# A change to a kernel

A Trainium2 kernel in Tile for eight cores. Each change is traced through the code before it is run; then its result is given, and at the end why.

## The inputs

From the reference program:

~~~python
kernel_name = 'mk_conv_preact_d2_conv_nchw768_32eb48'
~~~

The reference program's inputs, by name, type and shape, before any split over the cores:

~~~text
x: bfloat16 [2, 768, 64, 64]
L0_conv_in_proj_w: bfloat16 [1536, 768]
L0_conv_conv_w: bfloat16 [1536, 1, 3, 3]
L0_conv_conv_b: bfloat16 [1536]
L0_conv_x_proj_w: bfloat16 [56, 1536]
L0_conv_dt_w: bfloat16 [1, 1536, 48]
L0_conv_dt_b: bfloat16 [1, 1536]
L0_conv_A_log: bfloat16 [1, 1536, 4]
L0_conv_D_param: bfloat16 [1, 1536]
L0_conv_ln_g: bfloat16 [1536]
L0_conv_ln_b: bfloat16 [1536]
L0_conv_out_proj_w: bfloat16 [768, 1536]
L1_conv_W_qkv: bfloat16 [768, 768]
L1_conv_W_out: bfloat16 [768, 768]
L1_conv_temp: bfloat16 [12, 1]
~~~

## The kernel

This version passes the check below. Lines that stand in the diff are not repeated here, as marked.

~~~python
import concourse.bass as bass
import concourse.tile as tile
from concourse import mybir
from contextlib import ExitStack
BF = mybir.dt.bfloat16
F32 = mybir.dt.float32
AF = mybir.ActivationFunctionType
ALU = mybir.AluOpType
AX = mybir.AxisListType
# ... lines 10 to 22 stand in the diff
        "L0_conv_in_proj_w": (q, None),
        "L0_conv_conv_w": (q, None, None, None),
        "L0_conv_conv_b": (q,),
        "L0_conv_x_proj_w": (None, q),
        "L0_conv_dt_w": (None, q, None),
        "L0_conv_dt_b": (None, q),
        "L0_conv_A_log": (None, q, None),
        "L0_conv_D_param": (None, q),
    }
def kernel(tc: tile.TileContext, ins: dict, outs: list) -> None:
    with tc.manual_schedule(engines={ET.PE, ET.Activation, ET.DVE, ET.Pool, ET.SP}):
        body(tc, ins, outs)
def body(tc, ins, outs):
    nc = tc.nc
    PE, V, S, P, SY = nc.tensor, nc.vector, nc.scalar, nc.gpsimd, nc.sync
    x = ins["x"].rearrange("b c h w -> b c (h w)")
    out = outs[0].rearrange("b c h w -> b c (h w)")
    def gather(dst, src, repeat, kind="repeat"):
        with tc.collective(replica_groups=G8, shared_outs=[dst], sems=1) as cc:
            (recv,) = cc.sems
            inc = cc.remote_dma_broadcast_einops(dst, src, remote_sem=recv, **{kind: repeat})
            cc.wait_inc(recv, inc, acquire=[dst])
    es = ExitStack()
    cst = es.enter_context(tc.tile_pool(name="cst", bufs=1))
    wrk = es.enter_context(tc.tile_pool(name="wrk", bufs=2))
    drm = es.enter_context(tc.tile_pool(name="drm", bufs=2, space=bass.MemoryType.DRAM))
    pp = es.enter_context(tc.psum_pool(name="pp", bufs=2))
    def psum(tag, shape=(128, H), dtype=F32):
# ... lines 51 to 59 stand in the diff
            SY.dma_start(out=xt[b][:, 3 * h:3 * h + 3], in_=xk[b, :, 3 * h:3 * h + 3, bass.ds(pid_sy * H, H)])
    def small(shape, src, name, dtype=BF):
        t = cst.tile(shape, dtype, name=name)
        S.dma_start(out=t[:], in_=src)
        return t
    with nc.allow_non_contiguous_dma("small parameter loads"):
        cw_b = small([128, 3, 9], ins["L0_conv_conv_w"].rearrange("(j p) o a b -> p j (o a b)", p=128), "cw_b")
        cb_b = small([128, 3], ins["L0_conv_conv_b"].rearrange("(j p) -> p j", p=128), "cb_b")
        xpw = small([56, 384], ins["L0_conv_x_proj_w"][:, :], "xpw")
        dtw = small([128, 3, 48], ins["L0_conv_dt_w"].rearrange("o (j p) r -> p (o j) r", p=128), "dtw")
        dtb_b = small([128, 3], ins["L0_conv_dt_b"].rearrange("o (j p) -> p (o j)", p=128), "dtb_b")
        al_b = small([128, 3, 4], ins["L0_conv_A_log"].rearrange("o (j p) n -> p (o j) n", p=128), "al_b")
        dp_b = small([128, 3], ins["L0_conv_D_param"].rearrange("o (j p) -> p (o j)", p=128), "dp_b")
        tp_b = small([128, 12], ins["L1_conv_temp"].rearrange("h o -> (h o)").partition_broadcast(128), "tp_b")
    SY.dma_start(out=inw[:], in_=ins["L0_conv_in_proj_w"].rearrange("(j p) c -> p j c", p=128))
    xc = {}
    def load_x(c):
# ... lines 77 to 95 stand in the diff
    pid_t = PE.partition_id()
    bt4 = PE.snap((pid_t // 4) * 4)
    ident = cst.tile([128, 128], BF, name="ident")
    identf = cst.tile([128, 128], F32, name="identf")
    for t in (ident, identf):
        P.memset(t[:], 1.0)
        P.affine_select(out=t[:], in_=t[:], compare_op=ALU.is_equal, fill=0.0, base=0,
                        pattern=[[-1, 128]], channel_multiplier=1)
    def band(shape, pattern, cm, width, val, name, dtype=F32, pool=None):
        t = pool[0].tile(shape, dtype, name=name, **pool[1]) if pool else cst.tile(shape, dtype, name=name)
        P.memset(t[:], val)
        P.affine_select(out=t[:], in_=t[:], compare_op=ALU.is_ge, fill=0.0, base=0,
                        pattern=pattern, channel_multiplier=cm)
        P.affine_select(out=t[:], in_=t[:], compare_op=ALU.is_ge, fill=0.0, base=width - 1,
                        pattern=[[-a, n] for a, n in pattern], channel_multiplier=-cm)
        return t
    eg = band([128, 6, 32], [[128, 6], [-24, 32]], 1, 24, 1.0 / 192.0, "eg")
    egt = band([32, 768], [[1, 768]], -24, 24, 1.0, "egt")
    ones_b = cst.tile([128, 1], BF, name="ones_b")
    P.memset(ones_b[:], 1.0)
    nhalf = cst.tile([128, 4], F32, name="nhalf")
    P.memset(nhalf[:], -0.5)
    def group_affine(mva, n, name):
        st = cst.tile([128, 6, n, 2], F32, name=name + "_s")
        V.tensor_reduce(st[:].rearrange("p k b s -> p (k b s)"), mva[:].rearrange("p r f -> p f r"), AX.X, ALU.add)
        g_ps = psum("ms", [32, n, 2])
        for k in range(6):
            PE.matmul(g_ps[:], eg[:, k, :], st[:, k], start=(k == 0), stop=(k == 5))
        g = cst.tile([32, n, 2], F32, name=name + "_g")
        V.tensor_copy(g[:], g_ps[:])
        v = cst.tile([32, n], F32, name=name + "_v")
        V.tensor_tensor(v[:], g[:, :, 0], g[:, :, 0], ALU.mult)
        V.tensor_tensor(v[:], g[:, :, 1], v[:], ALU.subtract)
        V.tensor_scalar(v[:], v[:], 0.0, 1e-5, ALU.max, ALU.add)
        r = cst.tile([32, n, 2], F32, name=name + "_r")
        P.tensor_tensor(r[:, :, 0], v[:], nhalf[0:32, 0:n], ALU.pow)
        V.scalar_tensor_tensor(r[:, :, 1], g[:, :, 0], -1.0, r[:, :, 0], ALU.mult, ALU.mult)
        o_ps = psum("ms", [128, 6, n, 2])
        for k in range(6):
            PE.matmul(o_ps[:, k], egt[:, k * 128:(k + 1) * 128], r[:], start=True, stop=True)
        o = cst.tile([128, 6, n, 2], F32, name=name + "_o")
        V.tensor_copy(o[:], o_ps[:])
        return o
    def square_mean(mv, n):
        tmp = wrk.tile([128, 12], F32, name="mtmp")
        V.tensor_tensor(tmp[:, 0:n], mv[:, :, 0], mv[:, :, 0], ALU.mult)
# ... lines 142 to 148 stand in the diff
        S.activation(scr[:], xt[b][:, k], AF.Square, scale=float(H) ** -0.5, accum_out=mv[:, i, 1:2])
    bs = cst.tile([128, 8, 6], F32, name="bs")
    for i in range(nd):
        k, b = divmod(i, 2)
        V.bn_stats(bs[:, i], xt[b][:, k])
        V.bn_aggr(mv[:, i], bs[:, i])
# ... lines 155 to 161 stand in the diff
            PE.transpose(tp[:, j * 128:(j + 1) * 128], inw[:, j, k * 128:(k + 1) * 128], ident[:])
        S.copy(inT[:, k], tp[:])
    def to_f32(t, shape, name):
# ... lines 165 to 179 stand in the diff
    for j in range(3):
        PE.transpose(tp[:, j], xpw[:, j * 128:(j + 1) * 128], ident[0:56, 0:56])
    S.copy(xpT[:], tp[:])
    tp = psum("ya", [48, 384], BF)
    for j in range(3):
        PE.transpose(tp[:, j * 128:(j + 1) * 128], dtw[:, j], ident[:])
    S.copy(dtT[:], tp[:])
    owT = cst.tile([128, 12, 768], BF, name="owT")
# ... lines 188 to 208 stand in the diff
    inS = cst.tile([128, 6, 384], BF, name="inS")
    for k in range(6):
        V.tensor_scalar(inS[:, k], inT[:, k], own[:, k, 0, 0:1], None, ALU.mult)
    tb = cst.tile([128, 6], BF, name="tb")
    V.tensor_copy(tb[:], own[:, :, 0, 1])
    ib = cst.tile([128, 3], F32, name="ib")
    def in_bias():
        ps = psum("ms", [128, 3])
        for j in range(3):
            for k in range(6):
# ... lines 219 to 236 stand in the diff
        if j == 2 and i + 2 < 8:
            load_x(i + 2)
        def evac():
            S.activation(xp[i][:, j, 1:9, 1:65], ps[:].rearrange("p (a b) -> p a b", b=64),
                         AF.Identity, bias=ib[:, j:j + 1])
            if j == 2 and i > 0:
# ... lines 243 to 248 stand in the diff
        for j in range(3):
            for k in range(6):
# ... lines 251 to 273 stand in the diff
            dgx[i] = wrk.tile([56, 8, H], BF, name="dgx", bufs=1)
# ... lines 275 to 283 stand in the diff
                      start=(r == 0), stop=(r == 3))
        def evac():
            xs[i] = wrk.tile([56, H], BF, name="xs")
            S.copy(xs[i][:], ps[:])
            if i == 0:
# ... lines 289 to 376 stand in the diff
            vv = wrk.tile([128, 2], F32, name="vv")
            V.tensor_tensor(vv[0:n], sm[0:n, :, 0], sm[0:n, :, 0], ALU.mult)
            V.tensor_tensor(vv[0:n], sm[0:n, :, 1], vv[0:n], ALU.subtract)
            V.tensor_scalar(vv[0:n], vv[0:n], 0.0, 1e-5, ALU.max, ALU.add)
            op["rs"] = wrk.tile([128, 2], F32, name="rs")
            P.tensor_tensor(op["rs"][0:n], vv[0:n], nhalf[0:n, 0:2], ALU.pow)
        return rest
    def op_bcast(k):
        n = TO[k]
        ps = psum("ms", [128, 2, n])
        for b in range(2):
            rt = wrk.tile([128, 128], F32, name="rt")
            V.tensor_scalar(rt[0:n], identf[0:n], 0.0, op["rs"][0:n, b:b + 1], ALU.mult, ALU.add)
            PE.matmul(ps[:, b], rt[0:n], identf[0:n, 0:n], start=True, stop=True)
        def rest():
            op["rb"] = wrk.tile([128, 1, 2, n], F32, name="rb", bufs=1)
            V.tensor_copy(op["rb"][:, 0], ps[:])
        return rest
    def op_mm(k, m2):
        n = TO[k]
        y = yr[k][:].rearrange("p (b q) j t -> p b q j t", b=2)
        ps = psum("cv", [128, 2, 2, n])
        for mi in range(2):
            m = 2 * m2 + mi
            for d in range(12):
                PE.matmul(ps[:, mi], owT[:, d, m * 128:(m + 1) * 128], y[:, :, d // 3, d % 3, :],
                          start=(d == 0), stop=(d == 11))
        def rest():
            z = wrk.tile([128, 2, 2, n], BF, name="z")
            V.tensor_tensor(z[:], ps[:], op["rb"][:].broadcast_to([128, 2, 2, n]), ALU.mult)
            for mi in range(2):
                m = 2 * m2 + mi
                xs_ = xr[:, m, :, OFF[k]:OFF[k] + n]
                V.scalar_tensor_tensor(xs_, z[:, mi], wb[:, m:m + 1], xs_, ALU.add, ALU.add)
                for b in range(2):
                    V.bn_stats(bs2[:, m, b, k], xr[:, m, b, OFF[k]:OFF[k] + n])
        return rest
# ... lines 414 to 422 stand in the diff
            PE.transpose(tp[:, k], nat[:, k * 128:(k + 1) * 128], ident[:])
        def evac():
            for h in range(2):
                S.copy(late[name][h][:, :, m * 128:(m + 1) * 128], tp[:, 3 * h:3 * h + 3])
        return evac
    def lw(name, k, m):
# ... lines 429 to 510 stand in the diff
    def run(fns):
        for fn in fns:
            d = fn()
            if d:
                deferred.append(d)
    def flush():
        for d in deferred:
# ... lines 518 to 553 stand in the diff
    mv2 = cst.tile([128, 12, 2], F32, name="mv2")
    for k in range(6):
        for b in range(2):
            V.bn_aggr(mv2[:, 2 * k + b], bs2[:, k, b].rearrange("p c s -> p (c s)"))
    square_mean(mv2[:], 12)
# ... lines 559 to 577 stand in the diff
        B[b]["nsq"] = cst.tile([128, 6], F32, name="nsq%d" % b)
    def sb_qkv(b, m):
        ps = psum("mm")
        for k in range(6):
            PE.matmul(ps[:], lw(W1, k, m), B[b]["xn"][k], start=(k == 0), stop=(k == 5))
        S.activation(B[b]["w2"][m], ps[:], AF.Square, accum_out=B[b]["nsq"][:, m:m + 1])
        V.tensor_copy(B[b]["w"][m], ps[:])
    def sb_norms_exchange(b):
        B[b]["nsa"] = cst.tile([128, 8, 6], F32, name="nsa%d" % b)
        gather(B[b]["nsa"][:], B[b]["nsq"][:], "R p f -> S p R f")
    def sb_pi(b):
        inv = wrk.tile([128, 6], F32, name="inv")
        V.tensor_reduce(inv[:], B[b]["nsa"][:].rearrange("p r f -> p f r"), AX.X, ALU.add)
        V.tensor_scalar(inv[:], inv[:], 1e-24, None, ALU.max)
        V.reciprocal(inv[:], inv[:])
        sel = wrk.tile([128, 6, 12], BF, name="sel")
        for k in range(6):
            V.scalar_tensor_tensor(sel[:, k], hmask[:, k], inv[:, k:k + 1], tp_b[:], ALU.mult, ALU.mult)
        lgt = psum("ms", [128, 4, 12])
        for t in range(4):
            for k in range(6):
                PE.matmul(lgt[:, t], B[b]["w2"][k][:, t * 128:(t + 1) * 128], sel[:, k], start=(k == 0), stop=(k == 5))
        mx = wrk.tile([128, 4], F32, name="mx")
        V.tensor_reduce(mx[:], lgt[:], AX.X, ALU.max)
        e = wrk.tile([128, 4, 12], F32, name="e")
        V.tensor_tensor(e[:], lgt[:], mx[:].unsqueeze(2).broadcast_to([128, 4, 12]), ALU.subtract)
        S.activation(e[:], e[:], AF.Exp)
        sx = wrk.tile([128, 4], F32, name="sx")
        V.tensor_reduce(sx[:], e[:], AX.X, ALU.add)
        V.reciprocal(sx[:], sx[:])
        pit = wrk.tile([128, 4, 12], BF, name="pit")
        V.tensor_tensor(pit[:], e[:], sx[:].unsqueeze(2).broadcast_to([128, 4, 12]), ALU.mult)
        tp = psum("ms", [12, 4, 128], BF)
        for t in range(4):
            PE.transpose(tp[:, t], pit[:, t], ident[:])
        pi = wrk.tile([12, H], BF, name="pi")
        pis = wrk.tile([12, 1], F32, name="pis")
        S.activation(pi[:], tp[:].rearrange("h a b -> h (a b)"), AF.Copy, accum_out=pis[:])
        B[b]["pi"], B[b]["pis"] = pi, pis
    def sb_dots(b):
        dots = cst.tile([128, 12], F32, name="dots%d" % b)
        ps = psum("ms", [128, 6])
        for k in range(6):
            PE.matmul(ps[:, k:k + 1], hsel[:, k * 128:(k + 1) * 128], B[b]["pis"][:], start=True, stop=True)
        V.tensor_copy(dots[:, 6:12], ps[:])
        for k in range(6):
            ps = psum("ya")
            PE.matmul(ps[:], hselb[:, k * 128:(k + 1) * 128], B[b]["pi"][:], start=True, stop=True)
            V.tensor_tensor(B[b]["wp"][k], ps[:], B[b]["w"][k], ALU.mult)
            sc = wrk.tile([128, H], BF, name="sc", tag="du")
            V.scalar_tensor_tensor(sc[:], B[b]["wp"][k], 1.0, B[b]["w"][k], ALU.mult, ALU.mult, accum_out=dots[:, k:k + 1])
        B[b]["dta"] = cst.tile([128, 8, 12], F32, name="dta%d" % b)
        gather(B[b]["dta"][:], dots[:], "R p f -> S p R f")
    def sb_attn(b):
        ds = wrk.tile([128, 12], F32, name="ds")
        V.tensor_reduce(ds[:], B[b]["dta"][:].rearrange("p r f -> p f r"), AX.X, ALU.add)
        V.tensor_scalar(ds[:, 6:12], ds[:, 6:12], 1e-8, None, ALU.add)
        V.reciprocal(ds[:, 6:12], ds[:, 6:12])
        V.tensor_tensor(ds[:, 0:6], ds[:, 0:6], ds[:, 6:12], ALU.mult)
        V.tensor_scalar(ds[:, 0:6], ds[:, 0:6], 1.0, -1.0, ALU.add, ALU.mult)
        V.reciprocal(ds[:, 0:6], ds[:, 0:6])
        for k in range(6):
            V.tensor_scalar(B[b]["wp"][k], B[b]["wp"][k], ds[:, k:k + 1], None, ALU.mult)
    def sb_out(b, m):
# ... lines 642 to 663 stand in the diff
    sb_norms_exchange(0)
    sb_norm(1)
    for m in range(3):
        sb_qkv(1, m)
    sb_pi(0)
    sb_dots(0)
    for m in range(3, 6):
        sb_qkv(1, m)
    sb_norms_exchange(1)
    sb_attn(0)
    for m in range(3):
        sb_out(0, m)
    sb_pi(1)
    for m in range(3, 5):
        sb_out(0, m)
    sb_dots(1)
    sb_out(0, 5)
    sb_attn(1)
    for m in range(6):
        sb_out(1, m)
    es.close()
~~~

## The check

Each version is built for the chip and then run in the instruction-level simulator with its race detector on. The run must end, and the outputs must be finite and agree with the reference within bounds. A version can fail by a data race, a semaphore race, a deadlock, NaN or inf, wrong values, a read of memory that it has not written, or a refusal by the build. The simulator fills memory that was never written with NaN and refuses most reads of bytes that still belong to an earlier tile. Tile gives a tile its slot at its first write; tiles of one tag take their slots in the order in which the code first writes them, while other ready work may be reordered; a deadlock over slots is found when the kernel is built.

## Change 1, to the kernel above

~~~diff
--- before.py
+++ after.py
@@ -10,13 +10,10 @@
 ET = mybir.EngineType
 G8 = [list(range(8))]
 H = 512
-HALVES = [[0], [1, 2], [3, 4], [5, 6], [7]]
-TU = [len(h) * H for h in HALVES]
-NU = len(TU)
-BASE = [sum(TU[:k]) for k in range(NU)]
-TO = [t // 8 for t in TU]
-OFF = [b // 8 for b in BASE]
-LA = 2
+NU = 8
+TK = 64
+GROUPS = [(0, 1), (2, 3), (4, 5), (6,), (7,)]
+LA = 3
 def input_shard_spec():
     q = ("core_b", "hbm")
     return {
@@ -51,9 +48,9 @@
         return pp.tile(list(shape), dtype, name=tag, tag=tag, bufs={"cv": 3, "ms": 1}.get(tag, 2))
     pid_sy = SY.snap(SY.partition_id())
     bsy = SY.snap(pid_sy // 4)
-    inw = wrk.tile([128, 3, 768], BF, name="inw", tag="u")
-    xt = [wrk.tile([128, 6, H], BF, name="xt0", tag="u"),
-          wrk.tile([128, 6, H], BF, name="xt1", tag="yb", bufs=1)]
+    inw = wrk.tile([128, 3, 768], BF, name="inw", tag="dgx", bufs=1)
+    xtt = wrk.tile([128, 2, 6, H], BF, name="xtt", tag="rep")
+    xt = [xtt[:, 0], xtt[:, 1]]
     xk = x.rearrange("b (k p) l -> b p k l", p=128)
     for h in range(2):
         for b in range(2):
@@ -77,19 +74,21 @@
         xc[c] = wrk.tile([128, 6, H], BF, name="xc")
         SY.dma_start(out=xc[c][:], in_=xk[bass.ds(bsy, 1), :, :, c * H:(c + 1) * H].rearrange("b p k l -> p (b k) l"))
     stg = {}
+    nt = {}
     def ow_nat(m):
-        stg[m] = wrk.tile([128, 1536], BF, name="nat", tag=("dA", "dA", "dA", "de", "nat", "nat")[m],
-                          bufs=(3, 3, 3, 2, 1, 1)[m])
-        SY.dma_start(out=stg[m][:], in_=ins["L0_conv_out_proj_w"][m * 128:(m + 1) * 128, :])
-    gb = wrk.tile([128, 2, 1536], BF, name="gbc", tag="yr", bufs=1)
+        if m % 2 == 0:
+            nt[m // 2] = wrk.tile([128, 2, 1536], BF, name="nat", tag=("Bc", "Bc", "yr")[m // 2])
+        stg[m] = nt[m // 2][:, m % 2]
+        SY.dma_start(out=stg[m], in_=ins["L0_conv_out_proj_w"][m * 128:(m + 1) * 128, :])
+    load_x(0)
+    for m in range(2):
+        ow_nat(m)
+    gb = wrk.tile([128, 2, 1536], BF, name="gbc", tag="yr")
     stg["g"], stg["b"] = gb[:, 0], gb[:, 1]
     SY.dma_start(out=stg["g"], in_=ins["L0_conv_ln_g"][:].partition_broadcast(128))
     SY.dma_start(out=stg["b"], in_=ins["L0_conv_ln_b"][:].partition_broadcast(128))
-    load_x(0)
-    for m in range(2):
-        ow_nat(m)
     load_x(1)
-    for m in range(2, 5):
+    for m in range(2, 6):
         ow_nat(m)
     pid_v = V.partition_id()
     bv = V.snap(pid_v // 4)
@@ -142,7 +141,7 @@
         V.tensor_tensor(mv[:, :, 1], mv[:, :, 1], tmp[:, 0:n], ALU.add)
     mv = cst.tile([128, 12, 2], F32, name="mv")
     nd = 8
-    scr = wrk.tile([128, H], BF, name="scr", tag="db", bufs=3)
+    scr = wrk.tile([128, H], BF, name="scr", tag="db", bufs=4)
     for i in range(nd, 12):
         k, b = divmod(i, 2)
         S.activation(scr[:], xt[b][:, k], AF.Copy, scale=1.0 / H, accum_out=mv[:, i, 0:1])
@@ -155,7 +154,7 @@
     square_mean(mv[:, 0:nd], nd)
     mva = cst.tile([128, 8, 24], F32, name="mva")
     gather(mva[:], mv[:].rearrange("p k s -> p (k s)"), "R p f -> S p R f")
-    inT = wrk.tile([128, 6, 384], BF, name="inT", tag="de")
+    inT = wrk.tile([128, 6, 384], BF, name="inT", tag="xp", bufs=3)
     for k in range(6):
         tp = psum("ya", [128, 384], BF)
         for j in range(3):
@@ -165,15 +164,19 @@
         o = cst.tile(shape, F32, name=name)
         V.tensor_copy(o[:], t[:])
         return o
-    cw = to_f32(cw_b, [128, 3, 9], "cw")
     cb = to_f32(cb_b, [128, 3], "cb")
     dtb = to_f32(dtb_b, [128, 3], "dtb")
     dp = to_f32(dp_b, [128, 3], "dp")
-    dg = cst.tile([128, 3, 9, 128], BF, name="dg")
     dD = cst.tile([128, 3, 128], BF, name="dD")
-    for j in range(3):
-        for t in range(9):
-            V.tensor_scalar(dg[:, j, t], ident[:], cw[:, j, t:t + 1], None, ALU.mult)
+    id3 = cst.tile([96, 32], F32, name="id3")
+    cwr = cst.tile([96, 3, 4, 3], F32, name="cwr")
+    for dx in range(3):
+        P.tensor_copy(id3[32 * dx:32 * dx + 32], identf[32 * dx:32 * dx + 32, 32 * dx:32 * dx + 32])
+        for c in range(4):
+            P.tensor_copy(cwr[32 * dx:32 * dx + 32, :, c, :], cw_b[32 * c:32 * c + 32, :, dx:9:3])
+    wc = cst.tile([96, 36, 32], BF, name="wc")
+    V.tensor_tensor(wc[:], id3[:].unsqueeze(1).broadcast_to([96, 36, 32]),
+                    cwr[:].rearrange("p j c d -> p (j c d)").unsqueeze(2).broadcast_to([96, 36, 32]), ALU.mult)
     xpT = cst.tile([128, 3, 56], BF, name="xpT")
     dtT = cst.tile([48, 384], BF, name="dtT")
     tp = psum("ya", [128, 3, 56], BF)
@@ -188,21 +191,19 @@
     wb = cst.tile([128, 6], F32, name="wb")
     def ow_prep(m):
         nat = stg[m]
-        pr = wrk.tile([128, 1536], BF, name="owp", tag="sq", bufs=1)
-        P.tensor_tensor(pr[:], nat[:], stg["b"], ALU.mult)
+        pr = wrk.tile([128, 1536], BF, name="owp", tag="yb")
+        V.scalar_tensor_tensor(pr[:], nat, 1.0, stg["b"], ALU.mult, ALU.mult, accum_out=wb[:, m:m + 1])
         sm = wrk.tile([128, 1], F32, name="owm")
-        V.scalar_tensor_tensor(nat[:], nat[:], 1.0, stg["g"], ALU.mult, ALU.mult, accum_out=sm[:])
+        V.scalar_tensor_tensor(nat, nat, 1.0, stg["g"], ALU.mult, ALU.mult, accum_out=sm[:])
         V.tensor_scalar(sm[:], sm[:], -1.0 / 1536.0, None, ALU.mult)
-        V.tensor_scalar(nat[:], nat[:], sm[:], None, ALU.add)
-        stg["p"] = pr
-    def ow_sum(m):
-        S.activation(stg["p"][:], stg["p"][:], AF.Copy, accum_out=wb[:, m:m + 1])
+        V.tensor_scalar(nat, nat, sm[:], None, ALU.add)
     def ow_tr(m):
         for a, b in ((0, 8), (8, 12)):
             tp = psum("cv", [128, b - a, 128], BF)
             for k in range(a, b):
                 PE.transpose(tp[:, k - a], stg[m][:, k * 128:(k + 1) * 128], ident[:])
             S.copy(owT[:, a:b, m * 128:(m + 1) * 128], tp[:])
+    ow_prep(0)
     ga1 = group_affine(mva, 2, "g1")
     own = cst.tile([128, 6, 1, 2], F32, name="own")
     V.tensor_copy(own[:], ga1[:, :, bass.ds(bv, 1), :])
@@ -219,18 +220,15 @@
                 PE.matmul(ps[:, j:j + 1], inT[:, k, j * 128:(j + 1) * 128], tb[:, k:k + 1], start=(k == 0), stop=(k == 5))
         V.tensor_copy(ib[:], ps[:])
     A = cst.tile([128, 3, 4], F32, name="A")
-    xp, u, xd, dgx, de, Bc, xs = {}, {}, {}, {}, {}, {}, {}
-    unit_of = {i: (k, n) for k in range(NU) for n, i in enumerate(HALVES[k])}
-    def xp_new(i):
-        xp[i] = wrk.tile([128, 3, 10, 66], BF, name="xp")
-        P.memset(xp[i][:, :, :, 0:66:65], 0.0)
-        if i == 0:
-            P.memset(xp[i][:, :, 0, :], 0.0)
-        if i == 7:
-            P.memset(xp[i][:, :, 9, :], 0.0)
+    xp, rp, u, xd, dgx, de, Bc, xs = {}, {}, {}, {}, {}, {}, {}, {}
     def in_proj(i, j):
         if j == 0:
-            xp_new(i)
+            xp[i] = wrk.tile([128, 3, 10, 66], BF, name="xp", bufs=3)
+            P.memset(xp[i][:, :, :, 0:66:65], 0.0)
+            if i == 0:
+                P.memset(xp[i][:, :, 0, :], 0.0)
+            if i == 7:
+                P.memset(xp[i][:, :, 9, :], 0.0)
         ps = psum("mm")
         for k in range(6):
             PE.matmul(ps[:], inS[:, k, j * 128:(j + 1) * 128], xc[i][:, k], start=(k == 0), stop=(k == 5))
@@ -243,6 +241,10 @@
                 if i > 1:
                     P.tensor_copy(xp[i - 1][:, :, 9, 1:65], xp[i][:, :, 1, 1:65])
                 P.tensor_copy(xp[i][:, :, 0, 1:65], xp[i - 1][:, :, 8, 1:65])
+                if i > 1:
+                    spread(i - 1)
+                if i == 7:
+                    spread(7)
         return evac
     def in_proj_row():
         ps = psum("ms", [128, 3, 64])
@@ -251,23 +253,28 @@
                 PE.matmul(ps[:, j], inS[:, k, j * 128:(j + 1) * 128], xc[1][:, k, 0:64], start=(k == 0), stop=(k == 5))
         for j in range(3):
             S.activation(xp[0][:, j, 9, 1:65], ps[:, j], AF.Identity, bias=ib[:, j:j + 1])
+    def spread(i):
+        rp[i] = wrk.tile([96, 3, 4, 660], BF, name="rep")
+        for c in range(4):
+            src = xp[i][32 * c:32 * c + 32].rearrange("p j a b -> p j (a b)")
+            for dx in range(3):
+                SY.dma_start(out=rp[i][32 * dx:32 * dx + 32, :, c, 0:658], in_=src[:, :, dx:dx + 658])
     def conv(i, j):
-        k, s = unit_of[i]
-        if j == 0 and s == 0:
-            u[k] = wrk.tile([128, 3, TU[k]], BF, name="u")
         ps = psum("cv")
-        for t in range(9):
-            dy, dx = divmod(t, 3)
-            PE.matmul(ps[:].rearrange("p (a b) -> p a b", b=64), dg[:, j, t],
-                      xp[i][:, j, dy:dy + 8, dx:dx + 64], start=(t == 0), stop=(t == 8))
+        for dy in range(3):
+            for c in range(4):
+                PE.matmul(ps[32 * c:32 * c + 32].rearrange("p (a b) -> p a b", b=64), wc[:, (4 * j + c) * 3 + dy],
+                          rp[i][:, j, c, dy * 66:dy * 66 + 528].rearrange("p (a b) -> p a b", b=66)[:, :, 0:64],
+                          start=(dy == 0), stop=(dy == 2), tile_position=(0, 32 * c))
         def evac():
-            S.activation(u[k][:, j, s * H:(s + 1) * H], ps[:], AF.Silu, bias=cb[:, j:j + 1])
+            if j == 0:
+                u[i] = wrk.tile([128, 3, H], BF, name="u", bufs=3)
+            S.activation(u[i][:, j], ps[:], AF.Silu, bias=cb[:, j:j + 1])
         return evac
     def xproj(i):
-        k, s = unit_of[i]
         ps = psum("ms", [56, H])
         for j in range(3):
-            PE.matmul(ps[:], xpT[:, j], u[k][:, j, s * H:(s + 1) * H], start=(j == 0), stop=(j == 2))
+            PE.matmul(ps[:], xpT[:, j], u[i][:, j], start=(j == 0), stop=(j == 2))
         def evac():
             xd[i] = wrk.tile([56, H], BF, name="xd")
             S.copy(xd[i][:], ps[:])
@@ -275,9 +282,7 @@
             gather(dgx[i][:], xd[i][:], "R p f -> S p R f")
         return evac
     def xsum(i):
-        k, s = unit_of[i]
-        if s == 0:
-            Bc[k] = [wrk.tile([128, TU[k]], BF, name="Bc%d" % n) for n in range(8)]
+        Bc[i] = wrk.tile([128, 8, H], BF, name="Bc")
         ps = psum("ms", [56, H])
         for r in range(4):
             PE.matmul(ps[:], ident[0:56, 0:56], dgx[i][:, bass.ds(bt4 + r, 1), :].rearrange("p o f -> p (o f)"),
@@ -289,88 +294,85 @@
                 return
             bcd = drm.tile([8, H], BF, name="bcd")
             SY.dma_start(out=bcd[:], in_=xs[i][48:56, :])
-            for n in (0, 4, 1, 5, 2, 6, 3, 7):
-                SY.dma_start(out=Bc[k][n][:, s * H:(s + 1) * H], in_=bcd[n, :].partition_broadcast(128))
+            for n in range(0, 8, 4):
+                SY.dma_start(out=Bc[i][:, n:n + 4], in_=bcd[n:n + 4, :].rearrange("n t -> (n t)").partition_broadcast(128))
         return evac
     def rows0():
         for n in (0, 4, 1, 5, 2, 6, 3, 7):
             ps = psum("mm")
             PE.matmul(ps[:], ident[0:56, 48 + n:49 + n].broadcast_to([56, 128]), xs[0][:], start=True, stop=True)
-            V.tensor_copy(Bc[0][n][:], ps[:])
+            V.tensor_copy(Bc[0][:, n], ps[:])
     def dtproj(i):
-        k, s = unit_of[i]
-        if s == 0:
-            de[k] = wrk.tile([128, 3, TU[k]], BF, name="de")
-        ps = [psum("cv") for _ in range(3)]
+        ps = [psum("mm"), psum("mm"), psum("ms")]
         for j in range(3):
             PE.matmul(ps[j][:], dtT[:, j * 128:(j + 1) * 128], xs[i][0:48, :], start=True, stop=True)
         def evac():
+            de[i] = wrk.tile([128, 3, H], BF, name="de")
             for j in range(3):
-                S.activation(de[k][:, j, s * H:(s + 1) * H], ps[j][:], AF.Softplus, bias=dtb[:, j:j + 1])
+                S.activation(de[i][:, j], ps[j][:], AF.Softplus, bias=dtb[:, j:j + 1])
         return evac
     hs = cst.tile([128, 12], F32, name="hs")
     V.memset(hs[:], 0.0)
     steps = [(k, j, n) for k in range(NU) for j in range(3) for n in range(4)]
     NS = len(steps)
     dA, db, hh, gg, dus, ya, yb, yr = {}, {}, {}, {}, {}, {}, {}, {}
+    group_of = {k: g for g, ks in enumerate(GROUPS) for k in ks}
     def ahead(s):
         k, j, n = steps[s]
-        t = TU[k]
         if n == 0:
-            dus[j] = wrk.tile([128, t], BF, name="du")
+            dus[j] = wrk.tile([128, H], BF, name="du")
             V.tensor_tensor(dus[j][:], de[k][:, j], u[k][:, j], ALU.mult)
-        dA[s] = wrk.tile([128, t], F32, name="dA", bufs=3)
+        dA[s] = wrk.tile([128, H], F32, name="dA", bufs=4)
         S.activation(dA[s][:], de[k][:, j], AF.Exp, scale=A[:, j, n:n + 1])
-        db[s] = wrk.tile([128, t], BF, name="db", bufs=3)
-        P.tensor_tensor(db[s][:], dus[j][:], Bc[k][n][:], ALU.mult)
+        db[s] = wrk.tile([128, H], BF, name="db", bufs=4)
+        P.tensor_tensor(db[s][:], dus[j][:], Bc[k][:, n], ALU.mult)
     def scan(s):
         k, j, n = steps[s]
-        hh[s] = wrk.tile([128, TU[k]], BF, name="hh", bufs=3)
+        hh[s] = wrk.tile([128, H], BF, name="hh", bufs=3)
         V.tensor_tensor_scan(hh[s][:], dA[s][:], db[s][:], hs[:, 4 * j + n:4 * j + n + 1], ALU.mult, ALU.add)
     def cmul(s):
         k, j, n = steps[s]
-        t = TU[k]
-        gg[s] = wrk.tile([128, t], BF, name="g", bufs=3)
-        V.tensor_tensor(gg[s][:], hh[s][:], Bc[k][4 + n][:], ALU.mult)
-        P.tensor_copy(hs[:, 4 * j + n:4 * j + n + 1], hh[s][:, t - 1:t])
+        gg[s] = wrk.tile([128, H], BF, name="g", bufs=4)
+        V.tensor_tensor(gg[s][:], hh[s][:], Bc[k][:, 4 + n], ALU.mult)
+        P.tensor_copy(hs[:, 4 * j + n:4 * j + n + 1], hh[s][:, H - 1:H])
     def yacc(s):
         k, j, n = steps[s]
-        hv = range(TU[k] // H)
         if n == 0:
             if j == 0:
-                yb[k] = wrk.tile([128, 8, 3, TO[k]], BF, name="yb", bufs=1)
-            ya[j] = [psum("ya") for _ in hv]
-            for h in hv:
-                PE.matmul(ya[j][h][:], dD[:, j], u[k][:, j, h * H:(h + 1) * H], start=True, stop=False)
-        for h in hv:
-            PE.matmul(ya[j][h][:], ident[:], gg[s][:, h * H:(h + 1) * H], start=False, stop=(n == 3))
-        if n == 3:
-            r = H // TO[k]
-            for h in hv:
-                S.copy(yb[k][:, r * h:r * h + r, j, :], ya[j][h][:].rearrange("p (s t) -> p s t", t=TO[k]))
+                yb[k] = wrk.tile([128, 8, 3, TK], BF, name="yb")
+            ya[j] = psum("ya")
+            PE.matmul(ya[j][:], dD[:, j], u[k][:, j], start=True, stop=False)
+        PE.matmul(ya[j][:], ident[:], gg[s][:], start=False, stop=(n == 3))
+        def evac():
+            S.copy(yb[k][:, :, j, :], ya[j][:].rearrange("p (s t) -> p s t", t=TK))
             if j == 2:
-                yr[k] = wrk.tile([128, 8, 3, TO[k]], BF, name="yr", bufs=1)
-                gather(yr[k][:], yb[k][:], "R p S c f -> S p R c f", "rearrange")
+                g = group_of[k]
+                n0 = GROUPS[g].index(k)
+                if n0 == 0:
+                    yr[g] = wrk.tile([128, 8, 3, TK * len(GROUPS[g])], BF, name="yr")
+                gather(yr[g][:, :, :, n0 * TK:(n0 + 1) * TK], yb[k][:], "R p S c f -> S p R c f", "rearrange")
+        return evac if n == 3 else None
     xr = cst.tile([128, 6, 2, 512], BF, name="xr")
     def xr_load(k):
         for b in range(2):
-            SY.dma_start(out=xr[:, :, b, OFF[k]:OFF[k] + TO[k]], in_=xk[b, :, :, bass.ds(pid_sy * TO[k] + BASE[k], TO[k])])
-    bs2 = cst.tile([128, 6, 2, NU, 6], F32, name="bs2")
+            SY.dma_start(out=xr[:, :, b, k * TK:(k + 1) * TK], in_=xk[b, :, :, bass.ds(pid_sy * TK + k * H, TK)])
+    NG = len(GROUPS)
+    TO = [TK * len(g) for g in GROUPS]
+    OFF = [TK * g[0] for g in GROUPS]
+    bs2 = cst.tile([128, 6, 2, NG, 6], F32, name="bs2")
     op = {}
     def op_sq(k, part):
-        if part == 0:
-            op["sq"] = wrk.tile([128, 8, 3, TO[k]], BF, name="sq", bufs=1)
-        a, b = 2 * part, 2 * part + 2
-        P.tensor_tensor(op["sq"][:, a:b], yr[k][:, a:b], yr[k][:, a:b], ALU.mult)
-    def yview(t, b, d, n):
-        return t.rearrange("p (b q) j t -> p b q j t", b=2)[:, b, d // 3, d % 3, :]
+        t = op["sq", part] = wrk.tile([128, 4, 3, TO[k]], BF, name="sq")
+        for a in range(0, 4, 2):
+            y = yr[k][:, 4 * part + a:4 * part + a + 2]
+            P.tensor_tensor(t[:, a:a + 2], y, y, ALU.mult)
     def op_stats(k):
         n = TO[k]
         ps = psum("ms", [128, 2, 2])
         for b in range(2):
-            for s, src in ((0, yr[k]), (1, op["sq"])):
+            for s, src in ((0, yr[k][:, 4 * b:4 * b + 4]), (1, op["sq", b])):
                 for d in range(12):
-                    PE.matmul(ps[0:n, b, s:s + 1], yview(src[:], b, d, n), ones_b[:], start=(d == 0), stop=(d == 11))
+                    PE.matmul(ps[0:n, b, s:s + 1], src[:, d // 3, d % 3, :], ones_b[:], start=(d == 0), stop=(d == 11))
         def rest():
             sm = wrk.tile([128, 2, 2], F32, name="sm")
             V.tensor_scalar(sm[0:n], ps[0:n], 1.0 / 1536.0, None, ALU.mult)
@@ -414,9 +416,9 @@
     late = {}
     def late_weights(name, m):
         if m == 0:
-            tags = {"L1_conv_W_qkv": ("xc", "xc"), "L1_conv_W_out": ("u", "de")}[name]
-            late[name] = [wrk.tile([128, 3, 768], BF, name=name + str(h), tag=tags[h]) for h in range(2)]
-        nat = wrk.tile([128, 768], BF, name="nat2", tag="nat", bufs=1)
+            tag, nb = {"L1_conv_W_qkv": ("xc", 2), "L1_conv_W_out": ("xp", 3)}[name]
+            late[name] = [wrk.tile([128, 3, 768], BF, name=name + str(h), tag=tag, bufs=nb) for h in range(2)]
+        nat = wrk.tile([128, 768], BF, name="nat2", tag="u", bufs=3)
         SY.dma_start(out=nat[:], in_=ins[name][m * 128:(m + 1) * 128, :])
         tp = psum("mm", [128, 6, 128], BF)
         for k in range(6):
@@ -429,82 +431,91 @@
         return late[name][k // 3][:, k % 3, m * 128:(m + 1) * 128]
     W1, W2 = "L1_conv_W_qkv", "L1_conv_W_out"
     S.activation(A[:], al_b[:], AF.Exp)
-    xp_fill = [in_proj(0, 0)]
+    fill = [in_proj(0, 0)]
     in_bias()
     V.tensor_scalar(A[:], A[:], -1.0, None, ALU.mult)
-    xp_fill.append(in_proj(0, 1))
-    for f in xp_fill:
+    fill.append(in_proj(0, 1))
+    for f in fill:
         f()
     in_proj(0, 2)()
     in_proj_row()
-    cv = [conv(0, j) for j in range(3)]
-    for f in cv:
-        f()
+    spread(0)
+    ow_prep(1)
     for j in range(3):
         V.tensor_scalar(dD[:, j], ident[:], dp[:, j:j + 1], None, ALU.mult)
+    for i in (1, 2):
+        f = [in_proj(i, 0), in_proj(i, 1)]
+        for g in f:
+            g()
+        in_proj(i, 2)()
+    f = [conv(0, j) for j in range(3)]
+    for g in f:
+        g()
     xproj(0)()
-    for m in range(5):
-        ow_prep(m)
-        ow_sum(m)
-        if m < 3:
-            in_proj(1, m)()
-            ow_tr(m)
+    ow_tr(0)
+    ow_tr(1)
+    ow_prep(2)
+    ow_prep(3)
+    f = [conv(1, j) for j in range(3)]
+    for g in f:
+        g()
     xsum(0)()
-    f = dtproj(0)
-    f()
     rows0()
-    def IP(i, *js):
-        return [lambda j=j: in_proj(i, j) for j in js]
-    def CV(i, *js):
-        return [lambda j=j: conv(i, j) for j in js]
-    def F(fn, *a):
-        return [lambda: fn(*a)]
-    plan = {}
-    def at(k, j, n, fns):
-        plan.setdefault((k, 4 * j + n), []).extend(fns)
-    for k in range(NU - 1):
-        nxt = HALVES[k + 1]
-        a = nxt[0]
-        if a < 7:
-            at(k, 0, 0, IP(a + 1, 0, 1))
-            at(k, 0, 1, IP(a + 1, 2))
-            at(k, 0, 2, CV(a, 0, 1, 2))
-            at(k, 0, 3, F(xproj, a))
-            at(k, 1, 1, F(xsum, a))
-            at(k, 1, 3, F(dtproj, a))
+    dtproj(0)()
+    plan, held = {}, []
+    def conv_hold(i, j):
+        held.append(conv(i, j))
+    def at(k, s, fn, *a):
+        plan.setdefault((k, s), []).append(lambda: fn(*a))
+    for j in range(3):
+        at(0, 1 + j // 2, in_proj, 3, j)
+        at(0, 5 + j // 2, in_proj, 4, j)
+        at(0, 9, conv, 2, j)
+    at(0, 0, xproj, 1)
+    at(0, 4, xsum, 1)
+    at(0, 7, dtproj, 1)
+    at(0, 10, xproj, 2)
+    at(0, 2, ow_tr, 2)
+    at(0, 2, ow_tr, 3)
+    at(0, 2, ow_prep, 4)
+    at(0, 3, ow_prep, 5)
+    at(0, 8, ow_tr, 4)
+    at(0, 8, ow_tr, 5)
+    for k in range(1, NU):
+        if k + 1 < NU:
+            at(k, 0, xsum, k + 1)
+            at(k, 1, dtproj, k + 1)
+        if k + 2 < NU:
+            if k == 1:
+                for j in range(3):
+                    at(1, 1, conv, 3, j)
+            at(k, 3, xproj, k + 2)
+        if k + 4 < NU:
+            for j in range(3):
+                at(k, 3 + j, in_proj, k + 4, j)
+        if k + 3 < NU:
+            for j in range(3):
+                at(k, 9 + j, conv_hold, k + 3, j)
+    for g, ks in enumerate(GROUPS[:-1]):
+        k = ks[-1] + 1
+        at(k, 4, op_sq, g, 0)
+        at(k, 6, op_sq, g, 1)
+        if len(ks) == 2:
+            at(k, 8, op_stats, g)
+            at(k, 10, op_bcast, g)
+            for m2 in range(3):
+                at(k + 1, 5 + m2, op_mm, g, m2)
         else:
-            at(k, 0, 1, CV(a, 0, 1))
-            at(k, 0, 2, CV(a, 2))
-            at(k, 0, 3, F(xproj, a))
-            at(k, 1, 1, F(xsum, a))
-            at(k, 1, 2, F(dtproj, a))
-        if len(nxt) == 2:
-            b = nxt[1]
-            if b < 7:
-                at(k, 0, 3, IP(b + 1, 0, 1))
-                at(k, 1, 0, IP(b + 1, 2))
-            at(k, 1, 1, CV(b, 0, 1, 2))
-            at(k, 1, 2, F(xproj, b))
-            at(k, 2, 0, F(xsum, b))
-            at(k, 2, 1, F(dtproj, b))
-    at(0, 1, 0, F(ow_tr, 3))
-    at(0, 1, 2, F(ow_tr, 4) + F(ow_nat, 5))
-    at(0, 2, 2, F(ow_prep, 5) + F(ow_sum, 5))
-    at(0, 2, 3, F(ow_tr, 5))
-    for k in range(1, NU):
-        o = k - 1
-        for p_ in range(4):
-            at(k, 1, 1 + p_ // 2, F(op_sq, o, p_))
-        at(k, 1, 3, F(op_stats, o))
-        at(k, 2, 2, F(op_bcast, o))
-        at(k, 2, 3, F(op_mm, o, 0))
-        at(k + 1, 0, 0, F(op_mm, o, 1))
-        at(k + 1, 0, 1 if k + 1 < NU else 0, F(op_mm, o, 2))
+            at(k, 8, op_stats, g)
+            at(k, 10, op_bcast, g)
+            at(k, 11, op_mm, g, 0)
+            at(k + 1, 0, op_mm, g, 1)
+            at(k + 1, 0, op_mm, g, 2)
     for k in range(NU):
-        at(min(k + 1, 3), 0, 0 if k < 4 else 1, F(xr_load, k))
+        at(min(k // 2 + 1, 4), 7 + k % 2, xr_load, k)
     for m in range(6):
-        at(4, 0, 2 + m // 3, F(late_weights, W1, m))
-        at(4, 1, m // 2, F(late_weights, W2, m))
+        at(5 if m < 3 else 6, (3, 4, 5)[m % 3], late_weights, W1, m)
+        at(6 if m < 3 else 7, (9, 10, 11, 1, 2, 3)[m], late_weights, W2, m)
     for s in range(LA):
         ahead(s)
     deferred = []
@@ -518,36 +529,31 @@
             d()
         deferred.clear()
     for s in range(NS + 2):
+        k, t = divmod(s, 12)
+        if s + LA < NS:
+            ahead(s + LA)
+        flush()
         if s < NS:
-            k, j, n = steps[s]
-            fresh = s + LA < NS and steps[s + LA][0] != steps[s + LA - 1][0]
-            if fresh:
-                flush()
-            if s + LA < NS:
-                ahead(s + LA)
-            flush()
             scan(s)
         if 0 <= s - 1 < NS:
             cmul(s - 1)
-        if s < NS:
-            run(plan.get((k, 4 * j + n), ()))
-        elif s == NS:
-            flush()
-            run(plan.get((NU, 0), ()))
         if 0 <= s - 2:
-            yacc(s - 2)
+            run([lambda: yacc(s - 2)])
+        if s < NS or t == 0:
+            run(plan.get((k, t), ()))
+        if t == 1:
+            deferred.extend(held)
+            held.clear()
     flush()
-    o = NU - 1
-    for p_ in range(4):
-        op_sq(o, p_)
+    o = NG - 1
+    op_sq(o, 0)
+    op_sq(o, 1)
     op_stats(o)()
     op_bcast(o)()
-    r = [op_mm(o, 0), op_mm(o, 1)]
-    r[0]()
-    r.append(op_mm(o, 2))
-    r[1]()
-    r[2]()
-    hsel = band([12, 768], [[1, 768]], -64, 64, 1.0, "hsel", pool=(wrk, dict(tag="u")))
+    r = [op_mm(o, m2) for m2 in range(3)]
+    for f in r:
+        f()
+    hsel = band([12, 768], [[1, 768]], -64, 64, 1.0, "hsel", pool=(wrk, dict(tag="u", bufs=3)))
     hselb = cst.tile([12, 768], BF, name="hselb")
     P.tensor_copy(hselb[:], hsel[:])
     hmask = band([128, 6, 12], [[128, 6], [-64, 12]], 1, 64, 1.0, "hmask")
@@ -559,19 +565,15 @@
     mva2 = cst.tile([128, 8, 24], F32, name="mva2")
     gather(mva2[:], mv2[:].rearrange("p k s -> p (k s)"), "R p f -> S p R f")
     ga2 = group_affine(mva2, 2, "g2")
-    def trio(b, name, tags):
-        t = [wrk.tile([128, 2, H], BF, name="%s%d%d" % (name, b, i), tag=tags[i],
-                      **({"bufs": 3} if tags[i] in ("g", "hh", "db") else {})) for i in range(3)]
-        return [t[k // 2][:, k % 2] for k in range(6)]
-    def single(b, name, tag):
-        t = wrk.tile([128, 6, H], BF, name="%s%d" % (name, b), tag=tag, bufs=1)
-        return [t[:, k] for k in range(6)]
+    def blocks(n, tag, **kw):
+        t = wrk.tile([128, n, H], BF, name="sb_" + tag, tag=tag, **kw)
+        return [t[:, k] for k in range(n)]
     B = [dict(), dict()]
     for b in range(2):
         B[b]["x1"] = [xr[:, k, b] for k in range(6)]
-    B[0].update(xn=single(0, "xn", "yr"), w=single(0, "w", "yb"), w2=single(0, "w2", "sq"), wp=trio(0, "wp", ("Bc0", "Bc1", "Bc2")))
-    B[1].update(xn=single(1, "xn", "dgx"), w=trio(1, "w", ("Bc3", "Bc4", "Bc5")), w2=trio(1, "w2", ("Bc6", "Bc7", "hh")),
-                wp=trio(1, "wp", ("g", "g", "g")))
+    t0, t1 = blocks(12, "rep"), blocks(12, "rep")
+    B[0].update(xn=t0[:6], w=t0[6:], w2=t1[:6], wp=t1[6:])
+    B[1].update(xn=blocks(6, "dgx", bufs=1), w=blocks(6, "Bc"), w2=blocks(6, "Bc"), wp=blocks(6, "yr"))
     def sb_norm(b):
         for k in range(6):
             V.tensor_scalar(B[b]["xn"][k], B[b]["x1"][k], ga2[:, k, b, 0:1], ga2[:, k, b, 1:2], ALU.mult, ALU.add)
@@ -642,22 +644,20 @@
         ps = psum("mm")
         for k in range(6):
             PE.matmul(ps[:], lw(W2, k, m), B[b]["wp"][k], start=(k == 0), stop=(k == 5))
-        ob = wrk.tile([128, H], BF, name="ob", tag="db", bufs=3)
+        ob = wrk.tile([128, H], BF, name="ob", tag="db", bufs=4)
         V.tensor_tensor(ob[:], ps[:], B[b]["x1"][m], ALU.add)
-        ogs = [wrk.tile([128, 1536], BF, name="og0", tag="dA", bufs=3),
-               wrk.tile([128, 1024], BF, name="og1", tag="xp"),
-               wrk.tile([128, 1536], BF, name="og2", tag="dA", bufs=3)]
-        where = [(0, 0), (0, 512), (1, 0), (2, 0), (2, 1024)]
+        tags = (("dA", 4),) * 4 if m % 2 == 0 else (("de", 2), ("de", 2), ("yb", 2), ("yb", 2))
+        ogs = [wrk.tile([128, 2 * H], BF, name="og%d" % i, tag=tg, bufs=nb) for i, (tg, nb) in enumerate(tags)]
         with tc.collective(replica_groups=G8, shared_outs=[o[:] for o in ogs], sems=1) as cc:
             (recv,) = cc.sems
             inc = 0
-            for k in range(NU):
-                g, o = where[k]
-                dst = ogs[g][:, o:o + TU[k]].rearrange("p (r t) -> p r t", r=8)
-                inc += cc.remote_dma_broadcast_einops(dst, ob[:, OFF[k]:OFF[k] + TO[k]], remote_sem=recv, repeat="R p t -> S p R t")
+            for i in range(4):
+                dst = ogs[i][:].rearrange("p (c r t) -> p c r t", c=2, r=8)
+                inc += cc.remote_dma_broadcast_einops(dst, ob[:, 128 * i:128 * i + 128].rearrange("p (c t) -> p c t", c=2),
+                                                      remote_sem=recv, repeat="R p c t -> S p c R t")
             cc.wait_inc(recv, inc, acquire=[o[:] for o in ogs])
-        for og, lo, n in ((ogs[0], 0, 1536), (ogs[1], 1536, 1024), (ogs[2], 2560, 1536)):
-            SY.dma_start(out=out[b, m * 128:(m + 1) * 128, lo:lo + n], in_=og[:])
+        for i in range(4):
+            SY.dma_start(out=out[b, m * 128:(m + 1) * 128, 1024 * i:1024 * i + 1024], in_=ogs[i][:])
     sb_norm(0)
     for m in range(6):
         sb_qkv(0, m)
~~~

### Trace

1. The diff in order.
 - Constants: eight units of H=512, TK=64, groups (0,1),(2,3),(4,5),(6,),(7,), LA=3.
 - Loads: `inw` moves to tag "dgx", `xtt` to "rep", weight pairs to "Bc","Bc","yr"; `gb` stays in "yr", now without `bufs=1`.
 - Setup: `inT` goes to "xp" (3 slots), `id3`, `cwr` and `wc` replace `dg`, and `ow_prep` moves onto VectorE with `accum_out` into `wb`.
 - Convolution: `spread` copies `xp` into `rep` [96,3,4,660], and `conv` uses column tiles.
 - Unit tiles: `u` has 3 slots, `Bc` is one tile per unit, `dtproj` uses "mm","mm","ms", and `yr` holds a group.
 - `late_weights`: W_out goes to "xp", and `nat2` goes to tag "u" with `bufs=3`.
 - A new plan, `conv_hold`, a new main loop, second-block buffers, and four output buffers per output block.

2. Do the convolution weights match? `cwr[32*dx+p,:,c,:]` takes `cw_b[32c+p,:,dx:9:3]`, that is taps dx, dx+3, dx+6, so dy=0,1,2. `wc` index `(4*j+c)*3+dy` is the flattened (j,c,d). The row sum over 96 partitions adds the three dx for the same channel. The values are right. Both VectorE inputs start at partition 0.

3. Does `spread` leave gaps? It writes 0:658 from `dx:dx+658`, at most 660. The last read at dy=2 is 132+7·66+63=657. Row 9 of xp[i-1] is copied before `spread(i - 1)`, and `in_proj_row` fills xp[0] before `spread(0)`. Edge columns and outer rows are memset. No unwritten byte is read.

4. Do the four column tiles share accumulation bits badly? They write quadrants 32c of one bank. The Trainium skill's PSUM page states that `first_mm` clears the bank only in the quadrants written, so the dy=0 start of tile c leaves the others alone. All have row position 0. That closes it.

5. PSUM slots: "cv" 3, "ms" 1, "mm" 2, "ya" 2 make eight banks. Held conv tiles occupy "cv" from (k,9), all of it from (k,11), to the flush at (k+1,2) for k=1..4. `op_mm` for pairs runs at (3,5..7), (5,5..7), (7,5..7), and for group 3 at (7,11) and (8,0), all outside those windows. `conv(3,j)` at (1,1) is evacuated at (1,2). No clash.

6. Space: counting the main tags, "u" falls from 12288 to 9216 bytes, "Bc" from 32768 to 16384 and "dA" from 12288 to 8192, against "rep" +31680, "xp" about +5900 and "yr" +6144. The rotating pool grows by under 2 KiB, while `dg` (6912) becomes `wc` (2304) in the constant pool. The net is a decrease, so the earlier fit carries over.

7. "rep": xtt, rep0, rep1, then rep2 at (0,3) needs conv(0), done in the prologue. rep3 at (0,7) needs conv(1), also done. rep4 at (1,6) needs conv(2) at (0,9). rep7 at (3,6) needs conv(5) at (2,9..11). Every reader is issued earlier.

8. "Bc" and "yr": Bc0 needs the first pair, read by `ow_tr(0)` and `ow_tr(1)` before `rows0()`. Bc1 at (0,5) needs `ow_tr` 2 and 3 at (0,2). Bc2 at (1,1) follows the last `cmul` of unit 0 at (1,0). yr0 at (1,2) follows `ow_tr` 4,5 at (0,8); yr2 at (5,2) follows `op_mm` of group 0 at (3,7). These hold.

9. Tag "u": `u[i]` gets its slot in conv's evacuation at j=0. Its last reader is `PE.matmul(ya[j][:], dD[:, j], u[k][:, j], ...)` with j=2, n=0. That is step (k,8), run two steps later by `run([lambda: yacc(s - 2)])`, so at (k,10). u3 at (1,2) follows u0's last read at (0,10). u5 at (3,2) follows u2's at (2,10). u7: conv(7) is issued at (4,9..11), moved to `deferred` at (5,1) and flushed at (5,2), after u4's last read at (4,10). The u tiles themselves rotate correctly.

10. Where does `nat2` fit in that rotation? `at(5 if m < 3 else 6, (3, 4, 5)[m % 3], late_weights, W1, m)` puts W1, m=0 at (5,3). Then u5 (from (3,2)), u6 (from (4,2)) and u7 (from (5,2)) fill all three slots. The earliest to be freed is u5, whose last read is the dD matmul at (5,10). u6 lasts to (6,10) and u7 to (7,10).

11. Can the load wait harmlessly until (5,10)? `SY.dma_start(out=nat[:], ...)` is nat's first write, so it waits for u5. In the same call `PE.transpose(tp[:, k], nat[...], ident[:])` goes onto TensorE at (5,3); only its evacuation is deferred. The kernel runs under `tc.manual_schedule(engines={ET.PE, ...})`, which names all five engines, so the written order is each queue's order. The TensorE page allows only weight loads to be pulled ahead; matmuls start in program order. The transposes therefore stand in front of the dD matmul of (5,10).

12. The cycle: transposes at (5,3) wait for nat's DMA; the DMA waits for u5's slot; the slot waits for the matmul at (5,10); that matmul stands behind the transposes. Could another slot serve? No: step 10 leaves none, and `u` and `nat2` both give 3 buffers. Could automatic reordering lift the later matmul? That would dissolve the cycle, but a manual schedule over PE speaks against it.

13. Remaining places. `dtproj` takes "ms" after `xsum`'s evacuation, flushed at (k,1). W_out in "xp" at (6,9) comes after all spreads at (3,6). The broadcast of four Bc rows pairs a [128,4,512] destination with a flattened 2048-element source; counts match, and whether the builder insists on equal shapes is not visible. The `og` tags reuse scan buffers long after their last readers.

14. Weighing: arithmetic, coverage and PSUM use hold. The one certain fault under in-order queues is the `nat2` load in tag "u" at unit 5, which closes a cycle with TensorE's own later read of u5. It does not depend on timing and would be found as a slot deadlock at build. The residual doubts are whether the builder may reorder and whether it accepts the flattened DMA shape. A deadlock is expected.

Verdict before the run: it deadlocks (chance of passing: 17 in 100).

### Result

The version deadlocked.

~~~text
concourse.bass_interp.DeadlockException: Deadlock detected!
Tile nat2_2456 (needed by I-2457, InstDMACopy from kernel.py::422) is waiting for a slot of tag 'u' of pool 'wrk' (bufs=3); all of that tag's slots are held by u_1760, u_2134, u_2427.
Tile db_2591 (needed by I-2592, InstTensorTensor from kernel.py::328) is waiting for a slot of tag 'db' (without tag= or offset=, a tile's tag is its name) of pool 'wrk' (bufs=4); all of that tag's slots are held by db_2442, db_2467, db_2497, db_2543.
If the tiles on a line above must be live at the same time, raise bufs= for their tag or give some of them another tag.
Core 0, ins I-2459, InstMatmult from kernel.py::425 deadlocked waiting for instruction I-2457, InstDMACopy from kernel.py::422 to complete in instruction I-2459
Core 0, ins I-2460, InstMatmult from kernel.py::425 deadlocked waiting for instruction I-2457, InstDMACopy from kernel.py::422 to complete in instruction I-2460
Core 0, ins I-2460, InstMatmult from kernel.py::425 deadlocked waiting for instruction I-2459, InstMatmult from kernel.py::425 to start in instruction I-2460
Core 0, ins I-2461, InstMatmult from kernel.py::425 deadlocked waiting for instruction I-2459, InstMatmult from kernel.py::425 to start in instruction I-2461
Core 0, ins I-2462, InstMatmult from kernel.py::425 deadlocked waiting for instruction I-2461, InstMatmult from /opt
~~~

## Trying a fix

Steps 10 to 12 found this fault: nat2_2456 waits for tag 'u', held by u_1760, u_2134 and u_2427, and matmults I-2459 and I-2460 wait for DMA I-2457. db_2591 follows from it. `nat2` needs a slot that no later TensorE read frees, so a tag of its own.

~~~diff
--- before.py
+++ after.py
@@ -419,5 +419,5 @@
             tag, nb = {"L1_conv_W_qkv": ("xc", 2), "L1_conv_W_out": ("xp", 3)}[name]
             late[name] = [wrk.tile([128, 3, 768], BF, name=name + str(h), tag=tag, bufs=nb) for h in range(2)]
-        nat = wrk.tile([128, 768], BF, name="nat2", tag="u", bufs=3)
+        nat = wrk.tile([128, 768], BF, name="nat2", tag="nat", bufs=1)
         SY.dma_start(out=nat[:], in_=ins[name][m * 128:(m + 1) * 128, :])
         tp = psum("mm", [128, 6, 128], BF)
~~~

Each `nat2` now waits only for the transposes of the previous one, already ahead on TensorE. The tag adds 1536 bytes per partition. The rotating tags had grown by about 1.7 KiB and the constants shrunk by about 4.3 KiB, so the total stays below the passing kernel's. The other rotations appear to follow their last readers. The main doubt is a fault in the second block or its output exchange, which the deadlock hid. Chance of passing: 77 in 100.

The patched version passed the check.

The pass confirms that `nat2` in tag `u` caused the deadlock and that the total with the new tag fits; the patched version was not run on a chip. The patch cures the fault. It gives up 1536 bytes per partition, and with one slot each load waits for the previous tile's transposes. Planning the W1 calls from (5,10) on is another place to mend, untested.

## Why change 1 failed

The deciding rule comes from the code, `manual_schedule` over `ET.PE`, and the message bears it out: a slot wait must not depend on a later instruction of a queue that itself waits for the tile. Before the change `nat2` was staged in tag "nat", which it shared only with the staging tiles of `ow_nat(4)` and `ow_nat(5)`, so its slot was freed by transposes that stand ahead of `nat2`'s own on TensorE, never by a later read.

On a chip. The build stops while the instructions are being ordered, so no program exists and nothing reaches a chip.

The trace in hindsight. Steps 10 to 12 decided it, and they hold. Recounted: u7 at (5,2) after u4's (4,10) holds; rep7 at (3,6) after conv(5) at (2,9..11) holds; 132+7·66+63=657 holds. Step 6's listed tags alone sum to +20176 bytes; the unlisted `de`, `du`, `db`, `hh`, `g` and `nat` give −18432, so +1744 fits "under 2 KiB". With the 1536 bytes that the patch adds, the growth is 3280, still less than `dg` to `wc` saves. Step 12's doubt about reordering is settled by the failing run: it deadlocked, so the later matmul was not lifted over the transposes. The second waiting tile, `db`, is likely downstream: the `op_mm` matmuls of (5,5) stand behind the transposes, and `V.tensor_tensor(z[:], ps[:], ...)`, flushed at (5,6) ahead of that step's scan, waits for them on VectorE. Step 13's doubt about the flattened `Bc` DMA is settled for builder and simulator by the patched version, which keeps that line.

To carry over. When a staging tile moves into a tag that rotates with the main loop, count the live tiles at its first write and find the last reader of the tile that is freed first. If no slot is free and that reader is queued behind the staging tile's own consumer on an engine in manual order, the build deadlocks.
